# Rotary embedding of the query heads on the vector engine: order of the cosine and sine products, where the cosine product is held, and the tensor engine's reuse of the projection banks

A Trainium2 kernel in raw Bass, reviewed for correctness before it was run.

## The reference

~~~python
import numpy as np
import jax
import jax.numpy as jnp
def _softmax(x, axis=-1):
    return jax.nn.softmax(x, axis=axis)
def _gelu(x):
    return jax.nn.gelu(x, approximate=True)
def _silu(x):
    return jax.nn.silu(x)
def _sigmoid(x):
    return jax.nn.sigmoid(x)
def _layernorm(x, axis=-1, eps=1e-05):
    m = jnp.mean(x, axis=axis, keepdims=True)
    v = jnp.var(x, axis=axis, keepdims=True)
    return (x - m) / jnp.sqrt(v + eps)
def _scatter_add(tgt, idx, src, axis=0):
    return tgt.at[idx].add(src)
def _segment_sum(src, seg, n):
    return jax.ops.segment_sum(src, seg, n)
kernel_name = 'mk_adaln_d1_jaxref_r8_3d26af'
def setup_inputs(seed: int=0):
    np.random.seed(seed)
    _w = jnp.asarray
    def _L0_attn_setup():
        import jax, jax.numpy as jnp
        import numpy as np
        NORM_EPS = 1e-06
        QK_SCALE = 1.0 / 128.0
        ROTARY_BASE = 1250
        INFTY_APPROX = 1e+30
        B, T, M, H, D = (2, 256, 128, 8, 128)
        def _rmsnorm(x, eps=NORM_EPS):
            ms = jnp.mean(jnp.square(x), axis=-1, keepdims=True)
            return x / jnp.sqrt(ms + eps)
        def _rope(x, base=ROTARY_BASE):
            length, width = (x.shape[-2], x.shape[-1])
            half = width // 2
            pos = jnp.arange(length, dtype=x.dtype)[:, None]
            freqs = jnp.power(jnp.asarray(base, x.dtype), -jnp.arange(half, dtype=x.dtype) / half)[None, :]
            rad = pos * freqs
            cos = jnp.cos(rad)[None, None]
            sin = jnp.sin(rad)[None, None]
            even, odd = jnp.split(x, 2, axis=-1)
            return jnp.concatenate([even * cos - odd * sin, even * sin + odd * cos], axis=-1)
        key = jax.random.key(seed)
        ks = jax.random.split(key, 5)
        std = M ** (-0.5)
        return {'x': jax.random.normal(ks[0], (B, T, M), jnp.float32), 'wq': jax.random.normal(ks[1], (M, H, D), jnp.float32) * std, 'wk': jax.random.normal(ks[2], (M, H, D), jnp.float32) * std, 'wv': jax.random.normal(ks[3], (M, H, D), jnp.float32) * std, 'wo': jax.random.normal(ks[4], (H, D, M), jnp.float32) * std}
    _L0_attn_in = _L0_attn_setup()
    def _L0_ffn_setup():
        import jax, jax.numpy as jnp
        import numpy as np
        B, T, C = (2, 256, 128)
        E = 8
        K = 2
        DFF = 4 * C
        key = jax.random.key(seed)
        ks = jax.random.split(key, 7)
        s_in = 1.0 / np.sqrt(C)
        s_ff = 1.0 / np.sqrt(DFF)
        return {'inputs': jax.random.normal(ks[0], (B, T, C), dtype=jnp.float32), 'Wr': jax.random.uniform(ks[1], (C, E), jnp.float32, -s_in, s_in), 'br': jax.random.uniform(ks[2], (E,), jnp.float32, -s_in, s_in), 'W1': jax.random.uniform(ks[3], (E, C, DFF), jnp.float32, -s_in, s_in), 'b1': jax.random.uniform(ks[4], (E, DFF), jnp.float32, -s_in, s_in), 'W2': jax.random.uniform(ks[5], (E, DFF, C), jnp.float32, -s_ff, s_ff), 'b2': jax.random.uniform(ks[6], (E, C), jnp.float32, -s_ff, s_ff)}
    _L0_ffn_in = _L0_ffn_setup()
    _L0_c = _w((lambda *s: np.random.randn(*s).astype(np.float32) * 0.05)(32, 128))
    _L0_wmod = _w((lambda *s: np.random.randn(*s).astype(np.float32) * 0.05)(128, 6 * 128) * 128 ** (-0.5))
    _d = {'L0_attn_x': _L0_attn_in['x'], 'L0_attn_wq': _L0_attn_in['wq'], 'L0_attn_wk': _L0_attn_in['wk'], 'L0_attn_wv': _L0_attn_in['wv'], 'L0_attn_wo': _L0_attn_in['wo'], 'L0_ffn_Wr': _L0_ffn_in['Wr'], 'L0_ffn_br': _L0_ffn_in['br'], 'L0_ffn_W1': _L0_ffn_in['W1'], 'L0_ffn_b1': _L0_ffn_in['b1'], 'L0_ffn_W2': _L0_ffn_in['W2'], 'L0_ffn_b2': _L0_ffn_in['b2'], 'L0_c': _L0_c, 'L0_wmod': _L0_wmod}
    _x0 = _d['L0_attn_x']
    _d['L0_attn_x'] = jax.random.normal(jax.random.fold_in(jax.random.key(seed), 1), (32, 256, 128), dtype=_x0.dtype)
    del _x0
    return _d
def reference(L0_attn_x, L0_attn_wq, L0_attn_wk, L0_attn_wv, L0_attn_wo, L0_ffn_Wr, L0_ffn_br, L0_ffn_W1, L0_ffn_b1, L0_ffn_W2, L0_ffn_b2, L0_c, L0_wmod):
    def _L0_attn_ref(x, wq, wk, wv, wo):
        import jax, jax.numpy as jnp
        import numpy as np
        NORM_EPS = 1e-06
        QK_SCALE = 1.0 / 128.0
        ROTARY_BASE = 1250
        INFTY_APPROX = 1e+30
        B, T, M, H, D = (2, 256, 128, 8, 128)
        def _rmsnorm(x, eps=NORM_EPS):
            ms = jnp.mean(jnp.square(x), axis=-1, keepdims=True)
            return x / jnp.sqrt(ms + eps)
        def _rope(x, base=ROTARY_BASE):
            length, width = (x.shape[-2], x.shape[-1])
            half = width // 2
            pos = jnp.arange(length, dtype=x.dtype)[:, None]
            freqs = jnp.power(jnp.asarray(base, x.dtype), -jnp.arange(half, dtype=x.dtype) / half)[None, :]
            rad = pos * freqs
            cos = jnp.cos(rad)[None, None]
            sin = jnp.sin(rad)[None, None]
            even, odd = jnp.split(x, 2, axis=-1)
            return jnp.concatenate([even * cos - odd * sin, even * sin + odd * cos], axis=-1)
        q = jnp.einsum('bim,mhd->bhid', x, wq)
        k = jnp.einsum('bim,mhd->bhid', x, wk)
        v = jnp.einsum('bim,mhd->bhid', x, wv)
        q = _rmsnorm(q)
        k = _rmsnorm(k)
        q = _rope(q)
        k = _rope(k)
        mult = jnp.asarray(QK_SCALE ** 0.5, q.dtype)
        s = jnp.einsum('bhid,bhjd->bhij', q * mult, k * mult)
        t = s.shape[-1]
        mask = (jnp.arange(t)[:, None] < jnp.arange(t)[None, :]).astype(s.dtype)
        s = s - jnp.asarray(INFTY_APPROX, s.dtype) * mask[None, None]
        p = jax.nn.softmax(s, axis=-1)
        o = jnp.einsum('bhij,bhjd->bhid', p, v)
        return jnp.einsum('bhid,hdm->bim', o, wo)
    def _L0_ffn_ref(inputs, Wr, br, W1, b1, W2, b2):
        import jax, jax.numpy as jnp
        import numpy as np
        B, T, C = (2, 256, 128)
        E = 8
        K = 2
        DFF = 4 * C
        scores = jax.nn.softmax(inputs @ Wr + br, axis=-1)
        _, top_idx = jax.lax.top_k(scores, K)
        mask = jax.nn.one_hot(top_idx, E, dtype=scores.dtype).sum(-2)
        masked = jnp.where(mask > 0, scores, -jnp.inf)
        weights = jax.nn.softmax(masked, axis=-1)
        hid = jax.nn.gelu(jnp.einsum('btc,ecd->bted', inputs, W1) + b1, approximate=False)
        expert_out = jnp.einsum('bted,edc->btec', hid, W2) + b2
        expert_out = jnp.where(jnp.isnan(expert_out), 0.0, expert_out)
        return jnp.einsum('bte,btec->btc', weights, expert_out)
    x = L0_attn_x
    mod = (_silu(L0_c) @ L0_wmod).reshape(L0_c.shape[0], 6, 1, -1)
    sa, ca, ga, sb, cb, gb = (mod[:, 0], mod[:, 1], mod[:, 2], mod[:, 3], mod[:, 4], mod[:, 5])
    ga = (2 * (ga >= 0) - 1) * jnp.maximum(jnp.abs(ga), 0.25)
    gb = (2 * (gb >= 0) - 1) * jnp.maximum(jnp.abs(gb), 0.25)
    h = _layernorm(x, axis=-1) * (1 + ca) + sa
    x = x + ga * _L0_attn_ref(h, L0_attn_wq, L0_attn_wk, L0_attn_wv, L0_attn_wo)
    h = _layernorm(x, axis=-1) * (1 + cb) + sb
    x = x + gb * _L0_ffn_ref(h, L0_ffn_Wr, L0_ffn_br, L0_ffn_W1, L0_ffn_b1, L0_ffn_W2, L0_ffn_b2)
    return x
_drawn_inputs = setup_inputs
def setup_inputs(seed=0):
    import zlib
    import numpy as np
    out = dict(_drawn_inputs(seed))
    spreads = {}
    factors = {'L0_attn_wq': 5.968,
     'L0_attn_wk': 5.999,
     'L0_ffn_br': 5.926,
     'L0_ffn_b1': 8.0,
     'L0_ffn_b2': 8.0}
    for name, (base, spread) in spreads.items():
        noise = np.random.default_rng([zlib.crc32(name.encode()), seed]).standard_normal(out[name].shape)
        drawn = base * np.exp(spread * noise) if base else spread * noise
        out[name] = jnp.asarray(drawn.astype(out[name].dtype))
    for name, factor in factors.items():
        out[name] = (out[name] * factor).astype(out[name].dtype)
    return out
~~~

## The kernel before

This version passed the check below.

Parts that the change does not touch are left out, as marked.

~~~python
import math
from contextlib import ExitStack
import numpy as np
import concourse.bass as bass
from concourse import mybir
F32 = mybir.dt.float32
F16 = mybir.dt.float16
BF16 = mybir.dt.bfloat16
I32 = mybir.dt.int32
U32 = mybir.dt.uint32
ALU = mybir.AluOpType
ACT = mybir.ActivationFunctionType
AX = mybir.AxisListType
def adaln_block(nc, x, wq, wk, wv, wo, wr, br, w1, b1, w2, b2, c, wmod, rope_cos, rope_sin, out):
    NB, T, M = x.shape
    H, D = wq.shape[1], wq.shape[2]
    P = 128
    TT = T // P
    HD = H * D
    NU = 2 * TT
    LN_EPS, RMS_EPS = 1e-5, 1e-6
    WS = 64.0
    MASKED = -1e30
    NLN = NU * H
    NCH = NLN + 4 * TT
    E = wr.shape[1]
    K = 2
    F = w1.shape[2]
    FC = F // P
    NTOK = NB * T
    NTT = NB * TT
    TILE = 2 * P
    BIG = 2 * TILE
    NBIG = -(-(K * NTOK - E * (BIG - 1)) // BIG)
    NSMALL = (K * NTOK + E * (TILE - 1)) // TILE - 2 * NBIG
    NPAIR = -(-NSMALL // 2)
    SPARE = 2 * NBIG + NSMALL - K * NTOK // TILE
    NENT = NBIG + NSMALL
    NT = NBIG + NPAIR
    LATE = 4
    LAST = NB - LATE
    LT = LATE * TT
    LG = LT // 2
    TABLED = NB - LATE - 1
    NEARLY = -(-(K * TABLED * T - E * (BIG - 1)) // BIG)
    NREST = NBIG - NEARLY
    REGION = NTOK + TILE
    RW = M + 1
    GROUP = 2
    GT = GROUP * TT
    GROUPS = NB // GROUP
    SKIP = float(1 << 20)
    ctx = ExitStack()
    with ctx:
        phase = [ctx]
        def sb(name, shape, dt=F32):
            return phase[0].enter_context(nc.sbuf_tensor(name, shape, dt))
        def ps(name, shape, dt=F32):
            return phase[0].enter_context(nc.psum_tensor(name, shape, dt))
        def sem(name):
            return ctx.enter_context(nc.semaphore(name))
# ... lines 62 to 72 left out
        x_rows = nc.dram_tensor("x_rows", [(E * REGION + SPARE * TILE), RW], F32).ap()
        y_rows = nc.dram_tensor("y_rows", [K * NTOK, M], F32).ap()
        mod_dram = nc.dram_tensor("mod_dram", [NB, 2 * M], F32).ap()
# ... lines 76 to 115 left out
        EARLY = 3
# ... lines 117 to 141 left out
        VW = D + 2
        vals = [sb(f"vals{k}", [P, TT, H, VW]) for k in range(2)]
        NPR = 4
# ... lines 145 to 184 left out
        UN = [ps(f"unit{k}", [P, 2 * 512]) for k in range(2)]
        SC = [ps(f"scores{k}", [P, 512]) for k in range(2)]
        OP = [ps(f"pv{k}", [P, 512]) for k in range(2)]
# ... lines 188 to 203 left out
        S = {n: sem(n) for n in names}
# ... lines 205 to 224 left out
        STEPS = ONE_HOT
        SUMS = 3
        TURNED = {0: 2, 1: 3, 5: 0, 6: 1}
        VALUES = {2: 0, 3: 1}
        H_AT, Q_AT, H2_AT = 4, 5, 7
        XN_AT, XN2_AT = 2, 3
        BESIDE, TURN_AT = 2 * P + 8, 3 * P
        BACK_AT = {H_AT: 1, H_AT + 1: 0}
        HH = H // 2
        PIECE_FROM, HI_AT, LO_AT = 2, 5, 7
# ... lines 235 to 243 left out
        SLOTS = 6
        EARLY_STEPS, COUNT_STEPS, TABLE_STEPS = 14, 15, 46
        HALVES = BIG // TILE
# ... lines 247 to 278 left out
        def _(sp):
# ... lines 280 to 284 left out
            sp.dma_start(wk_sb, wk.rearrange("m h d -> m (h d)")).then_inc(S["wk_in"], 16)
            sp.dma_start(cos_sb[:, :, :], rope_cos.rearrange("(t p) d -> p t d", p=P)).then_inc(S["const_in"], 16)
            sp.dma_start(sin_sb[:, :, :], rope_sin.rearrange("(t p) d -> p t d", p=P)).then_inc(S["const_in"], 16)
            sp.dma_start(wv_sb, wv.rearrange("m h d -> m (h d)")).then_inc(S["wv_in"], 16)
            sp.dma_start(wo_sb.rearrange("p (h m) -> p h m", h=H), wo.rearrange("h d m -> d h m"))\
# ... lines 290 to 332 left out
            first_rows, fetch = entries(sp, 1, "early")
            sp.wait_ge(S["add_done"], HH * NB)
            sp.wait_ge(S["q_added"], HH * NB)
            sp.wait_ge(S["table_step"], EARLY_STEPS)
            for k in range(2):
# ... lines 338 to 344 left out
        def _(pool):
# ... lines 346 to 391 left out
            def body(half, parity, live):
# ... lines 393 to 395 left out
                def roots():
                    ssq_in, r = ssq[other], rr[other]
                    wait(pool, "guess_done", 2 * (n + 1))
                    wait(pool, "sq_done", cap(NU * H * n, NU * H * NB))
                    pool.tensor_tensor(out=vx[:, 0:NU * H], in0=ssq_in[:, :], in1=rms_eps[:, :], op=ALU.add)\
                        .then_inc(S["chain_done"], 1)
# ... lines 402 to 404 left out
                    pool.tensor_tensor(out=both[:, :, 0, :],
                                       in0=mv[other][:, :, 1:2].rearrange("p t o -> p o t").to_broadcast([P, 2, TT]),
                                       in1=eps, op=ALU.add).then_inc(S["chain_done"], 1)
                    wait(pool, "mv2_done", TT * (n - 3))
                    pool.tensor_tensor(out=both[:, :, 1, :],
                                       in0=mv2[parity][:, :, 1:2].rearrange("p t o -> p o t").to_broadcast([P, 2, TT]),
                                       in1=eps, op=ALU.add).then_inc(S["chain_done"], 1)
                    wait(pool, "chain_done", SUMS * (n + 2))
# ... lines 413 to 438 left out
                def add(h):
                    u, heads = h // 2, slice(h % 2 * HH * D, (h % 2 + 1) * HH * D)
                    wait(pool, "rope_done", 2 * NU * n + h + 1)
                    pool.tensor_tensor(out=roped[parity][:, u, heads], in0=roped[parity][:, u, heads],
                                       in1=rope_b[:, u % 2, heads], op=ALU.add)\
                        .then_inc(S["add_done" if h >= HH else "q_added"], 1)
                def scale_queries(t):
                    wait(pool, "rr_done", n + 2)
                    wait(pool, "q_added", HH * n)
                    v = roped[other][:, t, :].rearrange("p (h d) -> p h d", h=H)
                    r = rr[other][:, t * H:(t + 1) * H].rearrange("p (h o) -> p h o", o=1).to_broadcast([P, H, D])
                    pool.tensor_tensor(out=v, in0=v, in1=r, op=ALU.mult).then_inc(S["qs_done"], 1)
                def gated_residual():
# ... lines 452 to 455 left out
                    pool.tensor_tensor(out=a[:, :, :], in0=a[:, :, :],
                                       in1=ga_b[other][:, :].rearrange("p (o m) -> p o m", o=1)
                                           .to_broadcast([P, TT, M]), op=ALU.mult).then_inc(S["x2_done"], 1)
                    xs = x_all[:, bass.ds(TT * b, TT), :]
                    wait(pool, "x2_done", 2 * b + 1)
                    pool.tensor_tensor(out=xs, in0=xs, in1=a[:, :, :], op=ALU.add).then_inc(S["x2_done"], 1)
                def scatter(b, k, t, j):
# ... lines 463 to 465 left out
                    pool.indirect_dma_start(
                        out=x_rows, out_offset=bass.IndirectOffsetOnAxis(ap=at, axis=0),
                        in_=rows[k][:, j, t, :], in_offset=None).then_inc(S[f"scattered{k}"], 16)
                now = ST and not (isinstance(n, int) and n - 6 == LAST - 1)
                rest = not isinstance(n, int) or 0 <= n - 7 < LAST - 1
                if rest:
                    scatter(n - 7, other, 1, 0)
# ... lines 473 to 488 left out
                if ST:
                    b = n - 6
                    wait(pool, "place_e_done", b + 1)
                    pe3 = place_e[:, :, :].rearrange("p t (o e) -> p t o e", o=1).to_broadcast([P, TT, K, E])
                    pool.tensor_tensor(out=place_k[:, :, :].rearrange("p (t j) e -> p t j e", j=K),
                                       in0=one_hot[:, :, :].rearrange("p (t j) e -> p t j e", j=K), in1=pe3,
                                       op=ALU.mult).then_inc(S["place_k_done"], 1)
                if B:
                    if A:
                        wait(pool, "q_added", HH * n + 3)
                    scale_queries(1)
                if now:
                    scatter(n - 6, parity, 0, 0)
                if RT:
                    b = n - 5
                    wait(pool, "route_step", STEPS * b + E_REC)
                    pool.tensor_tensor(out=score[:, :, :], in0=e_lg[:, :, :],
                                       in1=e_rec[:, :].rearrange("p (t o) -> p t o", o=1).to_broadcast([P, TT, E]),
                                       op=ALU.mult).then_inc(S["scored"], 1)
                if X:
# ... lines 509 to 557 left out
        def _(act):
# ... lines 559 to 579 left out
            def body(half, parity, live):
                n = 2 * half + parity
                _, X, A, B, C, R, N2, RT, ST = live
                for h in range(H):
# ... lines 584 to 597 left out
                    if X and h == H_AT:
# ... lines 599 to 602 left out
                        wait(act, "h_ready", b)
                        nc.scalar.activation(h_t[:, :], UN[1][:, 0:T], ACT.Identity,
                                             scale=mod_t[:, 1, bass.ds(b, 1)],
                                             bias=mod_t[:, 0, bass.ds(b, 1)]).then_inc(S["ht32_done"], 1)
                    if A:
                        w, u = 2 * NU * n + h, h // 2
                        wait(act, "p_done", w + 1)
                        wait(act, "sq_done", HH * (w - 1))
                        if h == 0:
                            wait(act, "chain_done", SUMS * n + 1)
                        for j in range(HH):
                            c = HH * (h % 2) + j
                            nc.scalar.activation(squares[:, c * D:(c + 1) * D], UN[0][:, c * D:(c + 1) * D],
                                                 ACT.Square, accum_out=ssq[parity][:, u * H + c:u * H + c + 1])\
                                .then_inc(S["sq_done"], 1)
# ... lines 618 to 623 left out
                    if B and h in TURNED:
                        b = n - 1
                        u = TURNED[h]
                        t = u % TT
                        dst = (q_t if u < TT else k_t)[1 - parity]
                        wait(act, "tr_done", NU * b + list(TURNED).index(h) + 1)
                        wait(act, "s_done", H * (b - 1))
                        nc.scalar.activation(dst[:, :, t * P:(t + 1) * P],
                                             UN[1][:, :].rearrange("p (h c) -> p h c", h=H), ACT.Copy)\
                            .then_inc(S["tr_copied"], 1)
                    if h == 1 and (X or A or B or C or R or N2):
# ... lines 635 to 645 left out
                    if B and h in VALUES:
# ... lines 647 to 649 left out
                        nc.scalar.activation(vals[1 - parity][:, t, :, 0:D],
                                             UN[1][:, :].rearrange("p (h c) -> p h c", h=H), ACT.Copy,
                                             scale=1.0 / WS).then_inc(S["vals_ready"], 1)
                    if X and h == (XN_AT if n else XN_AT + 1):
                        b = n + 1
                        wait(act, "off_done", 2 * (n + 2))
# ... lines 656 to 675 left out
                    if N2 and h == H2_AT:
                        b = n - 4
                        wait(act, "h2t_done", b + 1)
                        late = isinstance(b, int) and b >= LAST
                        if not late:
                            wait(act, "rt_done", b)
                            wait(act, "h2_back", TT * b)
                        nc.scalar.activation(h2_late[:, b - LAST, :] if late else h2_t[:, :], UN[1][:, 0:T],
                                             ACT.Identity,
                                             scale=mod_t[:, 3, bass.ds(b, 1)],
# ... lines 686 to 696 left out
        def _(dve):
# ... lines 698 to 728 left out
            def biases():
                dve.wait_ge(S["router_in"], 16 * (TT + 1))
                nc.vector.tensor_copy(br_part[0][:, :], br_sb[:, :]).then_inc(S["br_parted"], 1)
                for k in range(2):
                    whole = br_rest[0] if k else br_sb
                    dve.wait_ge(S["br_parted"], 2 * k + 1)
                    nc.vector.tensor_tensor(out=br_rest[k][:, :], in0=whole[:, :], in1=br_part[k][:, :],
# ... lines 736 to 740 left out
            ROUTE = {
# ... lines 742 to 749 left out
            def early_counts():
                dve.wait_ge(S["count_done"], 1)
                link(nc.vector.tensor_copy(counts_i[:, :], UN[0][:, 0:E]))
                link(nc.vector.tensor_scalar(big_i[:, :], counts_i[:, :], BIG.bit_length() - 1, None,
                                             ALU.logical_shift_right))
# ... lines 755 to 778 left out
            def body(half, parity, live, heads=H):
# ... lines 780 to 782 left out
                def route(b, step):
                    at = STEPS * b
                    def after(k):
                        own = alone if step in (TOP_S0, TOP_S1, TOP_I0, TOP_I1) else wait
                        own(dve, "route_step", at + k)
                    lg = OP[0][:, BESIDE:BESIDE + TT * E].rearrange("p (t e) -> p t e", t=TT)
# ... lines 789 to 793 left out
                    elif step == LESS_TOP:
                        after(TOP_L1)
                        wait(dve, "route_exp", b)
                        ins = nc.vector.tensor_tensor(out=lg_m[:, :, :], in0=lg,
                                                      in1=top_l[:, :, 0:1].to_broadcast([P, TT, E]), op=ALU.subtract)
                    elif step == E_SUM:
                        wait(dve, "route_exp", b + 1)
# ... lines 801 to 813 left out
                    elif step == ONE_HOT:
                        after(TOP_I1)
                        wait(dve, "place_k_done", b)
                        ins = nc.vector.tensor_tensor(
                            out=one_hot[:, :, :].rearrange("p (t j) e -> p t j e", j=K),
                            in0=iota_e[:, :].rearrange("p (a o e) -> p a o e", a=1, o=1).to_broadcast([P, TT, K, E]),
                            in1=top_i[:, :, 0:K].rearrange("p t (j o) -> p t j o", o=1)
                                .to_broadcast([P, TT, K, E]), op=ALU.is_equal)
                    ins.then_inc(S["route_step"], 1)
                def first_weight_den():
# ... lines 824 to 829 left out
                def place_e_step():
# ... lines 831 to 833 left out
                    nc.vector.tensor_tensor(
                        out=place_e[:, :, :], in0=OP[1][:, BESIDE:BESIDE + TT * E].rearrange("p (t e) -> p t e", t=TT),
                        in1=base_e[:, :].rearrange("p (o e) -> p o e", o=1).to_broadcast([P, TT, E]), op=ALU.add)\
                        .then_inc(S["place_e_done"], 1)
                def place_step():
# ... lines 839 to 841 left out
                                                axis=AX.X).then_inc(S["place_ready"], 1)
                def copy_rows(h):
                    b, t = n - 5, BACK_AT[h]
                    wait(dve, "h2_back", TT * b + h - H_AT + 1)
                    if (not isinstance(b, int) or b >= 2) and h == H_AT:
                        dve.wait_ge(S[f"scattered{other}"], 16 * TT * K * (half + (parity - 7) // 2 + 1))
                    turned = OP[(h - 1) % 2][:, TURN_AT:TURN_AT + P].rearrange("p (j m) -> p j m", j=1)
                    nc.vector.tensor_copy(rows[other][:, :, t, 0:M], turned.to_broadcast([P, K, M]))\
                        .then_inc(S["rows_copied"], 1)
                def denominators(b, h):
                    wait(dve, "o_done", H * b + h + 1)
                    o = OP[h % 2][:, 0:TT * VW].rearrange("p (t c) -> p t c", t=TT)
                    nc.vector.reciprocal(den[:, h % 2, :], o[:, :, D:D + 1].rearrange("p t o -> p (t o)"))\
                        .then_inc(S["den_done"], 1)
                def add_head(b, h, t):
                    g = H * b + h
                    a = acc[parity if h < H - 1 else other]
                    o = OP[h % 2][:, 0:TT * VW].rearrange("p (t c) -> p t c", t=TT)
                    wait(dve, "den_done", g + 1)
                    if h == 0:
                        if t == 0:
                            wait(dve, "x2_done", 2 * (b - 1))
                        ins = nc.vector.tensor_scalar(a[:, t, :], o[:, t, 0:M], den[:, h % 2, t:t + 1], None,
                                                      ALU.mult)
                    else:
                        wait(dve, "acc_done", TT * (g - 1) + t + 1)
                        ins = nc.vector.scalar_tensor_tensor(out=a[:, t, :], in0=o[:, t, 0:M],
                                                             scalar=den[:, h % 2, t:t + 1], in1=a[:, t, :],
                                                             op0=ALU.mult, op1=ALU.add)
                    ins.then_inc(S["acc_done"], 1)
                def small(h, slot):
                    if ST and (h, slot) == (1, 2):
                        first_weight_den()
                    if ST and (h, slot) == (1, 4):
                        first_weight()
                    for k in ROUTE.get((h, slot), ()):
                        if RT:
                            route(n - 5, k)
                for h in range(heads):
                    w, u, bank = 2 * NU * n + h, h // 2, h % 2
                    t = u % TT
                    heads = slice(bank * HH * D, (bank + 1) * HH * D)
                    adds, ended = (C, (n - 2, h - 1)) if h else (R, (n - 3, H - 1))
                    if adds:
                        denominators(*ended)
                    small(h, 0)
                    if ST and h == 2:
                        place_e_step()
                    if ST and h == 3:
                        place_step()
                    if A:
                        wait(dve, "sq_done", HH * (w + 1))
                        wait(dve, "tr_done", NU * (n - 1))
                        nc.vector.tensor_tensor(
                            out=roped[parity][:, u, heads].rearrange("p (g c) -> p g c", c=D // 2),
                            in0=UN[0][:, heads].rearrange("p (g c) -> p g c", c=D // 2),
                            in1=cos_sb[:, t:t + 1, :].to_broadcast([P, 2 * HH, D // 2]),
                            op=ALU.mult).then_inc(S["ropea_done"], 1)
                    small(h, 1)
                    if adds:
                        add_head(*ended, 0)
                    small(h, 2)
                    if RT and h in BACK_AT:
                        copy_rows(h)
                    if adds:
                        add_head(*ended, 1)
                    small(h, 3)
                    if A:
                        if h < HH:
                            wait(dve, "add_done", HH * (n - 1) + h + 1)
                        elif n == 0:
                            wait(dve, "q_added", h - HH + 1)
                        nc.vector.tensor_tensor(
                            out=rope_b[:, u % 2, heads].rearrange("p (h s c) -> p h s c", h=HH, s=2),
                            in0=UN[0][:, heads].rearrange("p (h s c) -> p h s c", h=HH, s=2)[:, :, ::-1, :],
                            in1=sin_sb[:, t, :].rearrange("p (o s c) -> p o s c", o=1, s=2)
                                .to_broadcast([P, HH, 2, D // 2]),
                            op=ALU.mult).then_inc(S["rope_done"], 1)
                    if A and h < HH and n > 0:
                        wait(dve, "rope_done", w + 1)
                        nc.vector.tensor_tensor(out=roped[parity][:, u, heads], in0=roped[parity][:, u, heads],
                                                in1=rope_b[:, u % 2, heads], op=ALU.add).then_inc(S["q_added"], 1)
                    small(h, 4)
                    if h == LO_AT and expert_piece(n):
                        j, hi, lo = expert_piece(n)
                        wait(dve, "ex_hi_done", j + 1)
                        nc.vector.scalar_tensor_tensor(out=lo, in0=stage[j % 2], scalar=WS, in1=hi, op0=ALU.mult,
                                                       op1=ALU.subtract).then_inc(S["ex_split"], 1)
                    if n == 0 and h == H - 1:
                        value_weights()
                    if isinstance(n, int) and n == NB:
                        if h == 3:
                            early_counts()
                        elif h == 4:
                            early_ends()
                        elif h == 5:
                            early_experts()
                        elif h == 6:
                            early_rows()
                        elif h == 7:
                            early_table()
                    if R and h in (4, 5):
                        b = n - 3
                        for t in range(TT):
                            if h == 4:
                                alone(dve, "x2_done", 2 * b + 2)
                                nc.vector.bn_stats(bst2[:, t, :], x_all[:, bass.ds(TT * b + t, 1), :]
                                                   .rearrange("p o m -> p (o m)")).then_inc(S["stat2_done"], 1)
                            else:
                                alone(dve, "stat2_done", TT * b + t + 1)
                                alone(dve, "off_done", 2 * (n + 1))
                                nc.vector.bn_aggr(mv2[other][:, t, :], bst2[:, t, :]).then_inc(S["mv2_done"], 1)
                    if L and h == 6:
                        b = n + 2
                        alone(dve, f"x_in{parity}", 16 * (half + 2))
                        wait(dve, "mv_done", TT * b)
                        for k in range(TT):
                            nc.vector.bn_stats(bst[:, k, :], x_all[:, bass.ds(TT * b + k, 1), :]
                                               .rearrange("p o m -> p (o m)")).then_inc(S["stat_done"], 1)
                    if L and h == 7:
                        for k in range(TT):
                            alone(dve, "stat_done", TT * (n + 2) + k + 1)
                            nc.vector.bn_aggr(mv[parity][:, k, :], bst[:, k, :]).then_inc(S["mv_done"], 1)
                if n == -2:
                    modulation()
# ... lines 967 to 975 left out
        def _(pe):
# ... lines 977 to 1016 left out
            def body(half, parity, live):
                n = 2 * half + parity
                _, X, A, B, C, _, N2, RT, ST = live
                other = 1 - parity
                def values_times_probs(b, h):
                    g = H * b + h
                    if h == 0:
                        wait(pe, "vals_ready", TT * (b + 1))
                    wait(pe, "exp_done", 2 * (g + 1))
                    wait(pe, "acc_done", TT * (g - 1))
                    o, pr, v = OP[h % 2], probs[:, h % NPR, :], vals[parity]
                    if RT and h + 1 in BACK_AT:
                        t = BACK_AT[h + 1]
                        wait(pe, "h2t_copied", n - 4)
                        nc.tensor.transpose(o[:, TURN_AT:TURN_AT + P], h2_t[:, t * P:(t + 1) * P], ident[:, :])\
                            .then_inc(S["h2_back"], 1)
                    nc.tensor.matmul(o[:, 0:D + 1], pr[:, 0:P], v[:, 0, h, 0:D + 1], start=True, stop=True)
                    nc.tensor.matmul(o[:, VW:VW + D + 1], pr[:, P:2 * P], v[:, 0, h, 0:D + 1],
                                     start=True, stop=False)
                    nc.tensor.matmul(o[:, VW:VW + D + 1], pr[:, 2 * P:3 * P], v[:, 1, h, 0:D + 1],
                                     start=False, stop=True).then_inc(S["o_done"], 1)
                for h in range(H):
                    g = H * (n - 2) + h
                    if C:
                        wait(pe, "exp_done", 2 * (g - 1))
                    if C:
                        if h == 0:
                            wait(pe, "tr_copied", NU * (n - 1))
                        s, q, k = SC[h % 2], q_t[parity], k_t[parity]
                        diagonal = s[:, 0:2 * T].rearrange("p (a c) -> p a c", a=TT)[:, :, 0:P]
                        mask = causal_bf[:, :].rearrange("p (o c) -> p o c", o=1).to_broadcast([P, TT, P])
                        nc.tensor.matmul(s[:, P:T], k[:, h, 0:P], q[:, h, P:T], start=True, stop=True)
                        nc.tensor.matmul(diagonal, ident_bf[:, :], mask, start=True, stop=False)
                        nc.tensor.matmul(s[:, 0:P], k[:, h, 0:P], q[:, h, 0:P], start=False, stop=False)
                        nc.tensor.matmul(s[:, T:T + P], k[:, h, P:T], q[:, h, P:T], start=False, stop=True)\
                            .then_inc(S["s_done"], 1)
                    if A:
                        w, u = 2 * NU * n + h, h // 2
                        t, kind = u % TT, u // TT
                        if h == 0:
                            wait(pe, "h_ready", n + 1)
                        if n == 0 and h in (0, HH):
                            wait(pe, "split_done", 1 + h // HH)
                        wait(pe, "rope_done", w - 1)
                        toks = slice(t * P, (t + 1) * P)
                        c0 = kind * HD + (h % 2) * HH * D
                        split_product(UN[0][:, (h % 2) * HH * D:(h % 2 + 1) * HH * D], h_hi[parity][:, toks],
                                      h_lo[parity][:, toks], wqk_hi[:, c0:c0 + HH * D], wqk_lo[:, c0:c0 + HH * D])\
                            .then_inc(S["p_done"], 1)
                    if n == 0:
                        value_weights(h)
                    if (h == 0 and B) or (h == H_AT and X and not B) or (h == H2_AT and N2 and not B):
                        wait(pe, "h2t_copied", cap(n - 4, NB))
                        wait(pe, "ht32_done", cap(n + 1, NB))
                    if B and h in TURNED:
                        b, u = n - 1, TURNED[h]
                        if h == 1:
                            wait(pe, "tr_copied", NU * b + 1)
                        elif h == Q_AT:
                            if X:
                                wait(pe, "ht32_done", n + 2)
                            else:
                                wait(pe, "vals_ready", TT * n)
                        elif h == Q_AT + 1:
                            wait(pe, "tr_copied", NU * b + TT + 1)
                        if u >= TT:
                            wait(pe, "add_done", HH * b + 2 * (u - TT + 1))
                        else:
                            wait(pe, "qs_done", TT * b + u + 1)
                        for j in range(H):
                            ins = nc.tensor.transpose(UN[1][:, j * P:(j + 1) * P],
                                                      roped[other][:, u, j * D:(j + 1) * D], ident[:, :])
                        ins.then_inc(S["tr_done"], 1)
                    if B and h in VALUES:
                        b, t = n - 1, VALUES[h]
                        if isinstance(n, int) and n == 1:
                            wait(pe, "split_done", 3)
                        if t == 0:
                            wait(pe, "tr_copied", NU * b + TT)
                        else:
                            wait(pe, "vals_ready", TT * b + t)
                        toks = slice(t * P, (t + 1) * P)
                        split_product(UN[1], h_hi[other][:, toks], h_lo[other][:, toks],
                                      wvo_hi[:, :], wvo_lo[:, :]).then_inc(S["vw_done"], 1)
                    if X and h == H_AT:
                        b = n + 1
                        if B:
                            wait(pe, "vals_ready", TT * n)
                        wait(pe, "xn_ready", TT * (b + 1))
                        for t in range(TT):
                            ins = nc.tensor.transpose(UN[1][:, t * P:(t + 1) * P], xn[:, t, :], ident[:, :])
                        ins.then_inc(S["tx_done"], 1)
                    if N2 and h == H2_AT:
                        b = n - 4
                        if B:
                            wait(pe, "tr_copied", NU * n)
                        wait(pe, "xn2_done", TT * (b + 1))
                        for t in range(TT):
                            ins = nc.tensor.transpose(UN[1][:, t * P:(t + 1) * P], xn2[:, t, :], ident[:, :])
                        ins.then_inc(S["h2t_done"], 1)
                    if isinstance(n, int) and n == NB and h == 2:
                        wait(pe, "counted", TABLED)
                        wait(pe, "rope_done", 2 * NU * NB)
                        nc.tensor.matmul(UN[0][:, 0:E], ones_bf[:, :], counts[TABLED % 2][:, :], start=True, stop=True)\
                            .then_inc(S["count_done"], 1)
                    if RT and h == 1:
# ... lines 1123 to 1137 left out
                    if ST and h == 2:
# ... lines 1139 to 1142 left out
                        dst = OP[1][:, BESIDE:BESIDE + TT * E]
                        both = counts[parity][:, :].rearrange("p (o e) -> p o e", o=1).to_broadcast([P, TT, E])
                        nc.tensor.matmul(dst, before_bf[:, :], chosen[:, :, :], start=True, stop=False)
                        for t in range(1, TT):
# ... lines 1147 to 1164 left out
        GATE_STEPS = 8
        LATE_AT = {n: (n - 8,) for n in range(8, 14)} | {14: (6, 7)}
# ... lines 1167 to 1171 left out
        RING = 3
# ... lines 1173 to 1202 left out
        CS, CB = 4, 6
        LAST_SUMS = GROUPS - 3
# ... lines 1205 to 1210 left out
        XT = [ps(f"xt{k}", [P, 512]) for k in range(1)]
        UP = [ps(f"up{k}", [P, 1024]) for k in range(2)]
        DN = ps("down", [P, 512])
        RB = ps("routing", [P, 512])
        YR = ps("y_turned", [P, 512])
# ... lines 1216 to 1222 left out
        BOTH_FROM = 10
        def down_bank(i):
            return RB if i >= BOTH_FROM and i % 2 else DN
        @block.sync
        def _(sp):
# ... lines 1228 to 1232 left out
            def body(n, live):
                LOAD, _, _, _, _ = live
# ... lines 1235 to 1267 left out
        def _(pool):
# ... lines 1269 to 1283 left out
            pool.tensor_tensor(out=acc[mine][:, :, :], in0=acc[mine][:, :, :],
                               in1=ga_b[mine][:, :].rearrange("p (o m) -> p o m", o=1).to_broadcast([P, TT, M]),
                               op=ALU.mult).then_inc(S["x2_done"], 1)
            pool.wait_ge(S["x2_done"], 2 * b + 1)
# ... lines 1288 to 1318 left out
            def body(n, live):
                _, _, _, _, BACK = live
# ... lines 1321 to 1349 left out
        def _(act):
# ... lines 1351 to 1371 left out
            def late_rows(q):
                act.wait_ge(S["late_back"], q + 1)
                for k in range(2):
                    turned = (DN, RB)[q][:, k * T:(k + 1) * T].rearrange("p (j t m) -> p j t m", j=1, t=TT)
                    nc.scalar.activation(rows_l[:, 2 * q + k, :, :, 0:M], turned.to_broadcast([P, K, TT, M]),
                                         ACT.Copy).then_inc(S["late_rows"], 1)
            def late_tanh():
# ... lines 1379 to 1453 left out
        def _(dve):
# ... lines 1455 to 1486 left out
            def late_top(q):
# ... lines 1488 to 1492 left out
                nc.vector.tensor_tensor(out=less_l[:, own, :], in0=logits,
                                        in1=top_ll[:, own, 0:1].to_broadcast([P, LG, E]),
                                        op=ALU.subtract).then_inc(S["late_less"], 1)
            def late_score(q):
# ... lines 1497 to 1503 left out
                nc.vector.tensor_tensor(out=score_l[:, own, :], in0=exp_l[:, own, :],
                                        in1=rec_l[:, own].rearrange("p (g o) -> p g o", o=1).to_broadcast([P, LG, E]),
                                        op=ALU.mult).then_inc(S["late_score"], 1)
            def late_best(q):
# ... lines 1508 to 1521 left out
            def late_choice(q):
                own, each = slice(q * LG, (q + 1) * LG), slice(q * LG * K, (q + 1) * LG * K)
                dve.wait_ge(S["late_which"], (LG + 1) * (q + 1))
                nc.vector.tensor_tensor(
                    out=one_hot_l[:, each, :],
                    in0=iota_e[:, :].rearrange("p (o e) -> p o e", o=1).to_broadcast([P, LG * K, E]),
                    in1=top_fl[:, own, :].rearrange("p g (j o) -> p (g j) o", o=1).to_broadcast([P, LG * K, E]),
                    op=ALU.is_equal).then_inc(S["late_chosen"], 1)
                dve.wait_ge(S["late_chosen"], 2 * q + 1)
# ... lines 1531 to 1710 left out
            def gate(n):
                wait(dve, "mix_done", GT * (n + 1))
                wait(dve, "sum_done", n - 1)
                nc.vector.tensor_tensor(
                    out=gated[n % 2][:, :, :].rearrange("p (b t) m -> p b t m", b=GROUP),
                    in0=mixed[n % 2].rearrange("p (b t) m -> p b t m", b=GROUP),
                    in1=gb_all[:, GROUP * n:GROUP * (n + 1), :].rearrange("p b (o m) -> p b o m", o=1)
                        .to_broadcast([P, GROUP, TT, M]), op=ALU.mult).then_inc(S["gated"], 1)
            def residual(n):
                if n >= LAST_SUMS:
# ... lines 1721 to 1739 left out
        def _(pe):
# ... lines 1741 to 1788 left out
            def body(n, live):
# ... lines 1790 to 1799 left out
                if UPW:
                    mine = columns_of(n)
                    wait(pe, "x_split", n + 1)
                    for k in range(FC):
                        wait(pe, "gelu_done", FC * parts_to(n - 1) + len(parts(n - 1)) * (k + 1) if n else 0)
                        for one, at in mine:
                            dst = UP[k // 2][:, (k % 2) * 512 + at.start:(k % 2) * 512 + at.stop]
# ... lines 1807 to 1854 left out
_INS = ["L0_attn_x", "L0_attn_wq", "L0_attn_wk", "L0_attn_wv", "L0_attn_wo", "L0_ffn_Wr", "L0_ffn_br",
# ... lines 1856 to 1863 left out
def kernel(**inputs):
# ... lines 1865 to 1870 left out
    for name, a in [*given, ("rope_cos", cos), ("rope_sin", sin)]:
        arrays[f"in_{name}"] = a
        args.append(nc.dram_tensor(f"in_{name}", a.shape, mybir.dt.from_np(a.dtype), kind="ExternalInput").ap())
    args.append(nc.dram_tensor("out_x", given[0][1].shape, F32, kind="ExternalOutput").ap())
# ... lines 1875 to 1878 left out
~~~

## The change

For query heads after the first batch, the vector engine now takes the sine product first and then multiplies the projection by the cosines in place in `UN[0]`. The closing addition reads that PSUM result plus `rope_b` and writes `roped` once. `roped` is therefore not touched until the last step, so its wait on the transposes moves there. The tensor engine gains a wait on `q_added` before it refills a bank whose last reader is now that addition.

~~~diff
--- before.py
+++ after.py
@@ -880,8 +880,29 @@
                 for h in range(heads):
                     w, u, bank = 2 * NU * n + h, h // 2, h % 2
                     t = u % TT
                     heads = slice(bank * HH * D, (bank + 1) * HH * D)
+                    in_place = h < HH and n > 0
+                    def cosines():
+                        if not in_place:
+                            wait(dve, "tr_done", NU * (n - 1))
+                        turned = UN[0][:, heads] if in_place else roped[parity][:, u, heads]
+                        nc.vector.tensor_tensor(
+                            out=turned.rearrange("p (g c) -> p g c", c=D // 2),
+                            in0=UN[0][:, heads].rearrange("p (g c) -> p g c", c=D // 2),
+                            in1=cos_sb[:, t:t + 1, :].to_broadcast([P, 2 * HH, D // 2]),
+                            op=ALU.mult).then_inc(S["ropea_done"], 1)
+                    def sines():
+                        if h < HH:
+                            wait(dve, "add_done", HH * (n - 1) + h + 1)
+                        elif n == 0:
+                            wait(dve, "q_added", h - HH + 1)
+                        nc.vector.tensor_tensor(
+                            out=rope_b[:, u % 2, heads].rearrange("p (h s c) -> p h s c", h=HH, s=2),
+                            in0=UN[0][:, heads].rearrange("p (h s c) -> p h s c", h=HH, s=2)[:, :, ::-1, :],
+                            in1=sin_sb[:, t, :].rearrange("p (o s c) -> p o s c", o=1, s=2)
+                                .to_broadcast([P, HH, 2, D // 2]),
+                            op=ALU.mult).then_inc(S["rope_done"], 1)
                     adds, ended = (C, (n - 2, h - 1)) if h else (R, (n - 3, H - 1))
                     if adds:
                         denominators(*ended)
                     small(h, 0)
@@ -890,38 +911,31 @@
                     if ST and h == 3:
                         place_step()
                     if A:
                         wait(dve, "sq_done", HH * (w + 1))
-                        wait(dve, "tr_done", NU * (n - 1))
-                        nc.vector.tensor_tensor(
-                            out=roped[parity][:, u, heads].rearrange("p (g c) -> p g c", c=D // 2),
-                            in0=UN[0][:, heads].rearrange("p (g c) -> p g c", c=D // 2),
-                            in1=cos_sb[:, t:t + 1, :].to_broadcast([P, 2 * HH, D // 2]),
-                            op=ALU.mult).then_inc(S["ropea_done"], 1)
+                        if in_place:
+                            sines()
+                        else:
+                            cosines()
                     small(h, 1)
                     if adds:
                         add_head(*ended, 0)
                     small(h, 2)
                     if RT and h in BACK_AT:
                         copy_rows(h)
+                    if A and in_place:
+                        cosines()
                     if adds:
                         add_head(*ended, 1)
                     small(h, 3)
-                    if A:
-                        if h < HH:
-                            wait(dve, "add_done", HH * (n - 1) + h + 1)
-                        elif n == 0:
-                            wait(dve, "q_added", h - HH + 1)
-                        nc.vector.tensor_tensor(
-                            out=rope_b[:, u % 2, heads].rearrange("p (h s c) -> p h s c", h=HH, s=2),
-                            in0=UN[0][:, heads].rearrange("p (h s c) -> p h s c", h=HH, s=2)[:, :, ::-1, :],
-                            in1=sin_sb[:, t, :].rearrange("p (o s c) -> p o s c", o=1, s=2)
-                                .to_broadcast([P, HH, 2, D // 2]),
-                            op=ALU.mult).then_inc(S["rope_done"], 1)
-                    if A and h < HH and n > 0:
+                    if A and in_place:
                         wait(dve, "rope_done", w + 1)
-                        nc.vector.tensor_tensor(out=roped[parity][:, u, heads], in0=roped[parity][:, u, heads],
+                        wait(dve, "ropea_done", w + 1)
+                        wait(dve, "tr_done", NU * (n - 1))
+                        nc.vector.tensor_tensor(out=roped[parity][:, u, heads], in0=UN[0][:, heads],
                                                 in1=rope_b[:, u % 2, heads], op=ALU.add).then_inc(S["q_added"], 1)
+                    elif A:
+                        sines()
                     small(h, 4)
                     if h == LO_AT and expert_piece(n):
                         j, hi, lo = expert_piece(n)
                         wait(dve, "ex_hi_done", j + 1)
@@ -1057,8 +1071,11 @@
                             wait(pe, "h_ready", n + 1)
                         if n == 0 and h in (0, HH):
                             wait(pe, "split_done", 1 + h // HH)
                         wait(pe, "rope_done", w - 1)
+                        was, left = (n, h - 2) if h >= 2 else (n - 1, h - 2 + H)
+                        if was > 0 and left < HH:
+                            wait(pe, "q_added", HH * was + left + 1)
                         toks = slice(t * P, (t + 1) * P)
                         c0 = kind * HD + (h % 2) * HH * D
                         split_product(UN[0][:, (h % 2) * HH * D:(h % 2 + 1) * HH * D], h_hi[parity][:, toks],
                                       h_lo[parity][:, toks], wqk_hi[:, c0:c0 + HH * D], wqk_lo[:, c0:c0 + HH * D])\
~~~

## The check

The check is the build for the chip, then a run in the instruction-level simulator with its race detector on. The run must end, and the outputs must be finite and agree with the reference within bounds. The ways it can end:

A. it passes
B. a data race: two accesses to the same memory (SBUF, PSUM or DRAM) that nothing orders, a PSUM bank conflict among them
C. a semaphore race: a wait that different increments can meet, or an increment or clear that is not ordered with a wait and can change what the wait sees
D. deadlock or hang: instructions wait on each other for ever, whether the build finds the cycle, the simulator stops, or the run times out
E. NaN or inf turns up in an output or on the way
F. wrong values: finite, but they differ from the reference by more than the check allows
G. a read of memory that was never written or still holds another tile's data, or an access out of bounds
H. the build refuses the kernel: no space, an operand or instruction that the hardware rules do not allow, or a check of the builder such as low-precision accumulation
I. the chip stops the program with an error

## The review, before the run

Sizes: H = 8, HH = 4, NU = 4, D = 128. `UN[0]` is [128, 1024] fp32, so head group `h` uses exactly one 2 KiB bank, `h % 2`. `in_place` means h in 0..3 and n > 0.

**PE refilling a bank.** The product at `h` overwrites the bank of `h-2`. The old guard `wait(pe, "rope_done", w - 1)` covers only the sines of `h-2`, which now come before the cosine write and the addition's read.
- The new wait is `HH * was + left + 1` on `q_added`. Pool makes the four increments of n = 0 and DVE makes four per later trip, so the addition of (n, left) is increment 4n+left+1.
- At n = 1, h = 2 the wait is for 5, which is DVE's first addition.
- It applies to h = 2..5. For h = 6, 7 and for h = 0, 1 of the next trip, the previous user is h = 4..7. Those keep cosines then sines, so `rope_done` still suffices.
- The `count_done` matmul waits for every `rope_done`, after the last in-place addition in DVE order.

**Mixed incrementers of `q_added`.** At n = 0, h = 7 DVE waits for 4, so all of Pool's increments precede DVE's first. No new wait can be met by the wrong one.

**ACT against the in-place write.** `wait(dve, "sq_done", HH * (w + 1))` still stands before both products. All four squares of this bank are done before DVE writes it. ACT and PE may then be busy in the other bank, which is no collision.

**DVE against itself.** The addition reads `rope_b` and the new `UN[0]`. It waits `rope_done` w+1 and `ropea_done` w+1. Each semaphore gets one increment per `h`, so both numbers are exact.

The place that deserves the least trust is sines followed by cosines. Sines reads the bank and cosines overwrites it with no semaphore between. At n = 1 `adds` and `RT` are false, so the two are adjacent. This is write-after-read on one in-order engine. The Trainium skill's page "VectorE: DVE Perf Modes" reports same-engine stale data for read-after-write and says the next op does not start until the pipe empties. That makes this order safe on the machine. The residual doubt is a detector that wants a semaphore anyway; the code does use one for `bst` (`mv_done`).

**`roped`.** In the in-place case only the final addition writes it. `wait(dve, "tr_done", NU * (n - 1))` sits directly before, covering the transposes of batch n-2 in the same parity buffer. Pool's `scale_queries` precedes those through `qs_done`.

**`rope_b`.** Sines still waits `add_done` HH*(n-1)+h+1, Pool's read of h+4 in the previous trip. Reuse at h+4 in the same trip is as before.

**Deadlock.** Old sines stood where the new addition stands, after `add_head` and `small(h, 3)`. PE's dependence on DVE's progress is thus unchanged. Sines now waits for Pool's previous-trip addition earlier within the same `h`. In the code shown, that addition's own wait is only for `rope_done` of trip n-1. `tr_done` for n-2 is earlier in PE's queue.

**Python.** The closures are called in the iteration that defines them, before the later `for t` loop rebinds `t`. `n > 0` was already tested in DVE's body, so a loop-valued `n` is no new case there. `was > 0` is the same test on PE.

**Operand rules.** Each DVE instruction has one PSUM input and one SBUF input. The PSUM write is fp32, and the in-place access patterns are identical element for element. DVE does not change the written-bits, and the next use of the bank is a fresh projection, as before.

**Numerics.** Sines reads the untouched projection with halves reversed, then cosines scales it. The fp32 products and sum are the same as before. Nothing visible reads the raw projection afterwards.

Chances: A 0.80, B 0.10, C 0.01, D 0.03, E 0.01, F 0.02, G 0.01, H 0.02, I 0.00.

Forecast: A.

## The result

The version failed with a data race.

~~~text
RaceCondition: Single-core race (core 0)
WRITE(unit0) without proper synchronization with prior op READ(unit0) which is DVE instruction #40, but this WRITE is only synchronized with DVE instructions through #34.
Prior Instruction I-7335 : DVE TensorTensor wait:S[add_done]>=1 out=[dt.float32@rope_b_set:[[2048, 128], [1, 512]]] in=[dt.float32@unit0_set+64:[[1024, 128], [128, 4], [-64, 2], [1, 64]], dt.float32@sin_sb_set:[[256, 128], [0, 4], [1, 128]]] op=AluOpType.mult  update:S[rope_done]++1
Current Instruction I-7336 : DVE TensorTensor out=[dt.float32@unit0_set:[[1024, 128], [1, 512]]] in=[dt.float32@unit0_set:[[1024, 128], [1, 512]], dt.float32@cos_sb_set:[[128, 128], [0, 8], [1, 64]]] op=AluOpType.mult  update:S[ropea_done]++1
~~~

## The repair

A later version passed the same check. Against the failing version:

~~~diff
--- before.py
+++ after.py
@@ -877,19 +877,21 @@
                     for k in ROUTE.get((h, slot), ()):
                         if RT:
                             route(n - 5, k)
                 for h in range(heads):
                     w, u, bank = 2 * NU * n + h, h // 2, h % 2
                     t = u % TT
                     heads = slice(bank * HH * D, (bank + 1) * HH * D)
                     in_place = h < HH and n > 0
                     def cosines():
-                        if not in_place:
+                        if in_place:
+                            wait(dve, "rope_done", w + 1)
+                        else:
                             wait(dve, "tr_done", NU * (n - 1))
                         turned = UN[0][:, heads] if in_place else roped[parity][:, u, heads]
                         nc.vector.tensor_tensor(
                             out=turned.rearrange("p (g c) -> p g c", c=D // 2),
                             in0=UN[0][:, heads].rearrange("p (g c) -> p g c", c=D // 2),
                             in1=cos_sb[:, t:t + 1, :].to_broadcast([P, 2 * HH, D // 2]),
                             op=ALU.mult).then_inc(S["ropea_done"], 1)
                     def sines():
                         if h < HH:
@@ -922,19 +924,18 @@
                     small(h, 2)
                     if RT and h in BACK_AT:
                         copy_rows(h)
                     if A and in_place:
                         cosines()
                     if adds:
                         add_head(*ended, 1)
                     small(h, 3)
                     if A and in_place:
-                        wait(dve, "rope_done", w + 1)
                         wait(dve, "ropea_done", w + 1)
                         wait(dve, "tr_done", NU * (n - 1))
                         nc.vector.tensor_tensor(out=roped[parity][:, u, heads], in0=UN[0][:, heads],
                                                 in1=rope_b[:, u % 2, heads], op=ALU.add).then_inc(S["q_added"], 1)
                     elif A:
                         sines()
                     small(h, 4)
                     if h == LO_AT and expert_piece(n):
                         j, hi, lo = expert_piece(n)
~~~

## Which parts matter

Each of these was run through the same check:

- only the part of the repair at lines 886 to 886 (from `if not in_place:`) of the failing version: passed the check
- only the part of the repair at lines 931 to 931 (from `wait(dve, "rope_done", w + 1)`) of the failing version: failed with a data race, as before

## Why

The fault is a write-after-read on one PSUM bank, both sides on the vector engine, with no semaphore between them. For query heads after the first trip, `sines()` reads `UN[0][:, heads]`. Then `cosines()` overwrites the same bank through `turned = UN[0][:, heads] if in_place else ...`. The failing version gave `cosines()` a wait only under `if not in_place:`, so the in-place branch waits for nothing.

The message identifies the trip. The prior instruction waits `add_done>=1`, and the code's number is `HH * (n - 1) + h + 1`. With HH = 4 and h in 0..3, that equals 1 only for n = 1, h = 0. The operands agree: `rope_b_set` and `unit0_set` are both used in their first 512 columns, so `u % 2` is 0 and the bank is 0. This is the first in-place head of the run.

The order of events there is:
- DVE waits on `sq_done` for this bank's squares. That wait stands before both products, so it cannot cover a read that comes after it.
- The sines read the bank (I-7335) and will increment `rope_done`. Here w = 2·4·1 + 0 = 8, and eight increments came from n = 0, so this one is the ninth.
- The cosines overwrite the bank (I-7336). The instruction as printed carries no wait.
- Only later does `wait(dve, "rope_done", w + 1)` stand, directly before the addition.

The detector does not count program order on the vector engine as synchronisation for a read followed by an overwrite. It says the write is ordered after DVE only "through #34", while the read is #40. The old code had no such pair: its cosines wrote `roped`, its sines wrote `rope_b`, and neither wrote `UN[0]`.

The repair has two parts.
- **Line 886** makes the in-place branch wait `rope_done` for w + 1 before the cosine product. That count is met only by the completion of this head's sines, so the write cannot begin before the read has ended. This part alone passed. It is a real ordering of the two accesses, and the values computed are the same.
- **Line 931** drops the same wait before the addition. Alone, it failed with the same race. With line 886 in place, the dropped wait is redundant, because the cosines have already waited for that count and precede the addition in DVE's order. Since line 886 alone also passed, the removal is tidying.

The other waits by the addition have no part in this race. `ropea_done` orders the addition's read after the cosine write, and `tr_done` guards `roped`. The new `q_added` wait on PE guards the refill of a bank and also stays as it was in the passing version.

At later trips other DVE work lies between the two products when `adds` or `small` is active. The shown `den_done` wait in `add_head` covers `denominators`, which precedes the sines, so it would not order the pair. No failing run got that far, so this is not run.

DVE's own `stat_done` wait before the last `bn_aggr` of n = 0 brought its knowledge up to #34, which is the second `bn_stats` of h = 6 in that trip.

## On a chip

Nothing shown says that the chip would give wrong values. The Trainium skill's vector-engine page reports stale data for a read that follows a write on that engine, but no case of a later write overtaking an earlier read. The same page says that an instruction which is not held starts before its predecessor has drained, so it does not promise safety either; only the checker's objection is established.

## The review in hindsight

The review found the exact pair and called it the place of least trust. It named the missing semaphore and even the adjacency at n = 1, then gave B only 0.10.

The step that went wrong is the weight put on "That makes this order safe on the machine.", which left the detector as a "residual doubt". The check includes a race detector. Safety on the machine does not answer whether the detector takes program order as synchronisation.

The support was also weaker than stated. The cited page adds that a next instruction which is not held starts earlier. In its model, holding comes from start quadrants that differ. Both products start every operand at partition 0, so nothing shown would hold the second one.

The code gave a strong hint before any run. DVE waits on its own `mv_done` before `bn_stats` rewrites `bst`, which DVE's own `bn_aggr` read: a same-engine write-after-read guarded by a semaphore in a version that passed. The review mentions this and still treats it as a residual doubt. The `wait(dve, "rope_done", w + 1)` that the change left before the addition is the very count the cosine write needed, and it stands after that write.

The checks of `q_added`, of the refill by PE and of the mixed incrementers were right as far as the runs show: the repaired version keeps those lines and passes.

## What to carry to other kernels

When a change turns a separate output into an in-place one, list every earlier reader of that buffer, including readers on the same engine, and for each find, before the new write, a semaphore wait whose count needs that read's completion or, for a reader on the same engine, an explicit drain. The detector in this check did not accept program order on the vector engine for a read followed by an overwrite. A wait with the right count placed after the overwrite orders nothing for it.
